# Four graph-network layers: graph-conv LSTM, batch-norm MLP, three-adjacency convolution, masked attention

A Trainium2 kernel in Tile, and a series of changes to it. Each change is traced through the code, then its result is given.

The kernel runs four graph-network layers over tokens in blocks of 512, and the last phase treats blocks in pairs with a period of 52.5 schedule units. There each closure is registered with a time, and one loop over `sorted(events, key=lambda e: e[:2])` issues them; equal times go in order of registration. TensorE does the transposes and products into eight PSUM banks of tag `ps`, VectorE and ScalarE evacuate them, GpSimd takes the `-0.5` power and the bias, and SyncE moves `x1` and the output. Pool `pc` gives two slots per tag unless `bufs=` says otherwise and pool `pc1` gives one, so the event times decide whether an old tile's last reader is issued before the next tile's first write. Semaphores between engines are generated from the order in which the code issues accesses.

## The inputs

The reference program's inputs, by name, type and shape:

~~~text
x: float32 [128, 64, 256]
adj: float32 [64, 64]
L0_gnn_Wg0: float32 [256, 256]
L0_gnn_bg0: float32 [256]
L0_gnn_Wg1: float32 [256, 256]
L0_gnn_bg1: float32 [256]
L0_gnn_Wih: float32 [4, 1024, 256]
L0_gnn_Whh: float32 [4, 1024, 256]
L0_gnn_bih: float32 [4, 1024]
L0_gnn_bhh: float32 [4, 1024]
L1_gnn_W1: float32 [512, 256]
L1_gnn_b1: float32 [512]
L1_gnn_g1: float32 [512]
L1_gnn_be1: float32 [512]
L1_gnn_W2: float32 [256, 512]
L1_gnn_b2: float32 [256]
L1_gnn_g2: float32 [256]
L1_gnn_be2: float32 [256]
L2_gnn_W: float32 [3, 256, 256]
L2_gnn_bias: float32 [256]
L3_gnn_Wqkv: float32 [256, 768]
L3_gnn_Wo: float32 [256, 256]
~~~

## The kernel

This version passes the check below. Parts that the changes do not touch are left out, as marked.

~~~python
from contextlib import ExitStack
import concourse.bass as bass
import concourse.tile as tile
from concourse import mybir
from concourse.bass import ts
from concourse.masks import make_identity
from concourse._compat import with_exitstack
F32 = mybir.dt.float32
AF = mybir.ActivationFunctionType
ALU = mybir.AluOpType
AX = mybir.AxisListType
P = 128
EPS = 1e-5
NEG = -1e30
@with_exitstack
def kernel_body(ctx: ExitStack, tc: tile.TileContext, a: dict, out: bass.AP):
    nc = tc.nc
    x = a["x"]
    B, T, D = x.shape
    NT = B * T
    KC = D // P
    SUP = 512
    NS = NT // SUP
    Q = SUP // P
    GRP = 2048
    NG = NT // GRP
    GB = GRP // T
    SG = GRP // SUP
    H1 = a["W1T"].shape[1]
    HC = H1 // P
    NL = a["WihT"].shape[0]
    G4 = a["WihT"].shape[2]
    NM = G4 // P
    assert T == 64 and D == 256 and NT % GRP == 0
    def rows(t):
        return t.rearrange("b t d -> (b t) d").rearrange("(s q p) d -> s p q d", p=P, q=Q)
    x_r, out_r = rows(x), rows(out)
    ctx.enter_context(tc.manual_schedule())
    const = ctx.enter_context(tc.tile_pool(name="const", bufs=1))
    psum = ctx.enter_context(tc.tile_pool(name="psum", bufs=8, space=bass.MemoryType.PSUM))
    lns = ctx.enter_context(tc.tile_pool(name="lns", bufs=3))
    dram = ctx.enter_context(tc.tile_pool(name="dram", bufs=1, space=bass.MemoryType.DRAM))
    hpool = ctx.enter_context(tc.tile_pool(name="hpool", bufs=1))
    lstm = ExitStack()
    lwb = lstm.enter_context(tc.tile_pool(name="lwb", bufs=1))
    def other_end(name, bufs):
        scope = ExitStack()
        return scope, scope.enter_context(tc.tile_pool(name=name, bufs=bufs, side="right"))
# ... lines 49 to 51 left out
    def bank():
        return psum.tile([P, 512], F32, tag="ps", name="ps")
    def load_const(name, src, shape, pool=const, queue=nc.sync):
        t = pool.tile(shape, F32, tag=name, name=name)
        queue.dma_start(t, src)
        return t
    def row_bcast(name, src, n, pool=const, queue=nc.sync):
        return load_const(name, bass.AP(tensor=src.tensor, offset=src.offset, ap=[[0, P], [1, n]]),
                          [P, n], pool, queue)
    def weight(name, src, pool=const, queue=nc.sync):
        k, m = src.shape
        return load_const(name, src.rearrange("(c p) m -> p c m", p=P), [P, k // P, m], pool, queue)
    ident = const.tile([P, P], F32, tag="ident", name="ident")
    make_identity(nc, ident)
    ones = first.tile([P, P], F32, tag="ones", name="ones")
    nc.gpsimd.memset(ones, 1.0)
    mhalf = const.tile([P, 8], F32, tag="mhalf", name="mhalf")
    nc.gpsimd.memset(mhalf, -0.5)
    def block_diag(name, src):
        t = first.tile([P, P], F32, tag=name, name=name)
        nc.vector.memset(t, 0.0)
        for r in range(0, P, T):
            nc.scalar.dma_start(t[r : r + T, r : r + T], src)
        return t
    adjT_bd = block_diag("adjT_bd", a["adjT"])
# ... lines 77 to 79 left out
    warm = const.tile([P, 1], F32, tag="warm", name="warm")
    nc.scalar.activation(warm, mhalf[:, 0:1], AF.Relu)
    con = {}
    def more_constants():
        con["wg1"] = weight("wg1", a["Wg1"], first)
        con["bg1"] = load_const("bg1", a["bg1"], [P, KC], first)
        con["bih"] = load_const("bih", a["bih"], [P, NL, NM])
        con["bhh"] = load_const("bhh", a["bhh"], [P, NL, NM])
        con["bn1"] = load_const("bn1", a["bn1"], [P, 3, HC])
        con["bn2"] = load_const("bn2", a["bn2"], [P, 3, KC])
        con["w1"] = weight("w1", a["W1T"])
    lbias = const.tile([P, NL, NM], F32, tag="lbias", name="lbias")
    rs_col = const.tile([P, 1], F32, tag="rs_col", name="rs_col")
    rsb = first.tile([P, D], F32, tag="rsb", name="rsb")
    rs_row = first.tile([P, P], F32, tag="rs_row", name="rs_row")
    ahT = const.tile([P, P], F32, tag="ahT", name="ahT")
    deg = const.tile([P, 4], F32, tag="deg", name="deg")
    adj3 = const.tile([P, 3, P], F32, tag="adj3", name="adj3")
    smask = const.tile([P, P], F32, tag="smask", name="smask")
    def row_sums():
        nc.vector.reduce_sum(rs_col, adj_bd, axis=AX.X)
        nc.vector.tensor_scalar_mul(rsb, bg0, rs_col)
        ps = bank()
        nc.tensor.matmul(ps[:, :P], ones, adjT_bd, start=True, stop=True)
        nc.vector.tensor_copy(rs_row, ps[:, :P])
    def adjacencies():
        nc.vector.tensor_add(lbias, con["bih"], con["bhh"])
        scr = first.tile([P, P], F32, tag="scr", name="scr")
# ... lines 108 to 116 left out
        dd = first.tile([P, P], F32, tag="dd", name="dd")
# ... lines 118 to 127 left out
    def normalize(dd):
        ps = bank()
        nc.tensor.matmul(ps[:, :P], ones, dd, start=True, stop=True)
        nc.vector.scalar_tensor_tensor(ahT, ahT, deg[:, 3:4], ps[:, :P], op0=ALU.mult, op1=ALU.mult)
    def bcast_q(t):
        return t[:, None, :].to_broadcast([P, Q, t.shape[1]])
    def norm_of(pool, src):
        st = pool.tile([P, Q, 6], F32, tag="ln_st", name="ln_st")
        mv = pool.tile([P, Q, 2], F32, tag="ln_mv", name="ln_mv")
        rn = pool.tile([P, 2, Q], F32, tag="ln_rn", name="ln_rn")
        for q in range(Q):
            nc.vector.bn_stats(st[:, q, :], src[:, q, :])
            nc.vector.bn_aggr(mv[:, q, :], st[:, q, :])
        nc.vector.tensor_scalar_add(rn[:, 0, :], mv[:, :, 1], EPS)
        nc.gpsimd.tensor_tensor(rn[:, 0, :], rn[:, 0, :], mhalf[:, :Q], ALU.pow)
        nc.vector.scalar_tensor_tensor(rn[:, 1, :], mv[:, :, 0], -1.0, rn[:, 0, :],
                                       op0=ALU.mult, op1=ALU.mult)
        return rn
    def normalize_relu(h, src, rn):
        for q in range(Q):
            nc.scalar.activation(h[:, q, :], src[:, q, :], AF.Relu,
                                 bias=rn[:, 1, q : q + 1], scale=rn[:, 0, q : q + 1])
    def layernorm_relu(pool, src, tag="ln_h", bufs=None):
        rn = norm_of(pool, src)
        h = pool.tile([P, Q, D], F32, tag=tag, name=tag, bufs=bufs)
        normalize_relu(h, src, rn)
        return h
    def aggregate(pool, h, mT, tag, bufs=None):
        g = pool.tile([P, KC, SUP], F32, tag=tag, name=tag, bufs=bufs)
        for c in range(KC):
            p_ = bank()
            for q in range(Q):
                nc.tensor.matmul(p_[:, ts(q, P)], h[:, q, ts(c, P)], mT, start=True, stop=True)
            nc.vector.tensor_copy(g[:, c, :], p_)
        return g
    def to_token_major(src, add, dst):
        for q2 in range(0, Q, 2):
            p_ = bank().rearrange("p (q d) -> p q d", q=2)
            for q in range(2):
                for c in range(KC):
                    nc.tensor.transpose(p_[:, q, ts(c, P)], src(c, q2 + q), ident)
            nc.vector.tensor_add(dst[:, q2 : q2 + 2, :], add[:, q2 : q2 + 2, :], p_)
    hT = [(hpool if g < NG - 1 else hlast).tile([P, KC, GRP], F32, tag=f"hT{g}", name=f"hT{g}")
          for g in range(NG)]
    def place(s):
        return hbuf[s // SG], (s % SG) * SUP
    def graphs(s, c):
        v = hT[s // SG][:, c, :].rearrange("p (t b) -> p b t", b=GB)
        b = (s % SG) * (SUP // T)
        return v[:, b : b + SUP // T, :]
    def pipelined(gens, skew, live=()):
        gens, live, r = list(gens), list(live), 0
        while gens or live:
            if gens and r % skew == 0:
                live.insert(0, gens.pop(0))
            live = [g for g in live if next(g, "end") != "end"]
            r += 1
    A11, A12, A21, A22, S1, S2, S4 = range(7)
    S3 = A21
    OF = (None, A11, A12, S4, A22, S1, S2, S3)
    def load_lstm(src, tag, pool):
        w = pool.tile([P, 7, 4, P], F32, tag=tag, name=tag)
        v = src.rearrange("(c p) (g h m) -> h c p g m", p=P, g=4, m=P)
        for h in range(2):
            for c in range(2):
                nc.sync.dma_start(w[:, 2 * h + c], v[h, c])
        return w
    def weight_sums(w):
        g = nc.gpsimd
        g.tensor_add(w[:, S1], w[:, A21], w[:, A22])
        g.tensor_sub(w[:, S2], w[:, S1], w[:, A11])
        g.tensor_sub(w[:, S3], w[:, A11], w[:, A21])
        g.tensor_sub(w[:, S4], w[:, A12], w[:, S2])
    GATES = (("i", 0, AF.Sigmoid), ("g", 2, AF.Tanh), ("f", 1, AF.Sigmoid), ("o", 3, AF.Sigmoid))
    with tc.tile_pool(name="pa", bufs=2) as pa, tc.tile_pool(name="pax", bufs=3) as pax:
        def graph_part(s):
            xt = pax.tile([P, Q, D], F32, tag="xt", name="xt")
# ... lines 205 to 223 left out
            h1 = pa.tile([P, Q, D], F32, tag="h1", name="h1")
# ... lines 225 to 236 left out
            for o in range(KC):
# ... lines 238 to 241 left out
                t = pa.tile([P, SUP], F32, tag="h2", name="h2")
# ... lines 243 to 250 left out
    x1d = [dram.tile([P, Q, D], F32, tag=f"x1d{s}", name=f"x1d{s}") for s in range(NS)]
    pb, front, early = [], ExitStack(), [None] * 3
    def zslot(s, c):
        g, c0 = place(s)
        return g[:, c, c0 : c0 + SUP] if c < KC else zb[s][:, c - KC, :]
    def yslot(s, o):
        n, c = {(0, 0): (0, 0), (1, 1): (0, 1), (1, 0): (1, 1), (0, 1): (1, 0)}[s % 2, o]
        return zslot(s - s % 2 + n, c)
    def first_product(s):
        xt = pb[0].tile([P, Q, D], F32, tag="xt", name="xt")
# ... lines 261 to 263 left out
        hs = pb[0].tile([P, KC * SUP], F32, tag="hs", name="hs")
# ... lines 265 to 269 left out
        nc.sync.dma_start(x1d[s], xt)
        rn = norm_of(lns, xt)
        if s < len(early):
            yield
        h = hs.rearrange("p (q d) -> p q d", q=Q)
        normalize_relu(h, xt, rn)
        yield
        ag = aggregate(pb[0], h, ahT, "ag", 2)
# ... lines 278 to 285 left out
        for o in range(HC):
            nc.vector.bn_stats(st1[:, o, s, :], zslot(s, o))
            if s == NS - 1 and o % 2:
                bn_coeffs(lns, co1, st1, o - 1, o + 1, con["bn1"], "bn1")
        yield
    lg = lstm.enter_context(tc.tile_pool(name="lg", bufs=1))
    lh1 = lstm.enter_context(tc.tile_pool(name="lh1", bufs=1))
    even_state = ExitStack()
    lh0 = even_state.enter_context(tc.tile_pool(name="lh0", bufs=1))
    events = []
    def at(t, fn, *args):
        events.append((t, len(events), fn, args))
    def wide(v):
        return v.rearrange("p (w b) -> p w b", b=GB)
    def cols(blk, c, p, j):
        g, w0, n = blk
        v = hT[g][:, c, :].rearrange("p (t b) -> p t b", b=GB)
        return v[:, w0 * p + j : (w0 + n - 1) * p + j + 1 : p, :]
    def pairs_of(p):
        nw = T // p
        per = 512 // GB
        nblk = -(-nw // per)
        cut = [i * nw // nblk for i in range(nblk + 1)]
        parts = [(w0, w1 - w0) for w0, w1 in zip(cut, cut[1:])]
        if nblk % 2 == 0 and nw % nblk == 0:
            return [[(g, *w) for w in parts[k : k + 2]] for g in range(NG)
                    for k in range(0, nblk, 2)]
        return [[(g + d, *w) for d in range(2)] for g in range(0, NG, 2) for w in parts]
    def input_sums(st, j):
        b = [[cols(blk, c, st["p"], j) for c in range(KC)] for blk in st["blk"]]
        t = st["tx"] = []
        for k in range(4):
            t.append(wide(lg.tile([P, 512], F32, tag=f"tx{k}", name="tx")[:, : st["N"]]))
            yield nc.vector.tensor_sub(t[k], *((b[1][0], b[0][0]), (b[1][1], t[0]),
                                               (b[1][1], b[1][0]), (b[0][1], t[1 % len(t)]))[k])
    def state(st, n, h_of_o, last, j):
        o, tanh_c = (r["G"] for r in h_of_o)
        if last:
            for c in range(KC):
                nc.vector.tensor_mul(cols(st["blk"][n], c, st["p"], j),
                                     wide(o[:, n, c, : st["N"]]), wide(tanh_c[:, n, c, : st["N"]]))
            return
        if n == 0:
            st["h"] = st["pool"].tile([P, 2, KC, 512], F32, tag="h", name="h")
        nc.vector.tensor_mul(st["h"][:, n, :, : st["N"]], o[:, n, :, : st["N"]],
                             tanh_c[:, n, :, : st["N"]])
    def state_sums(st, engine):
        N = st["N"]
        t = st["th"] = st["pool"].tile([P, 3, 512], F32, tag="th", name="th")
        h = st["h"][:, :, :, :N]
        yield engine.tensor_sub(t[:, 0, :N], h[:, 1, 0], h[:, 0, 0])
        yield engine.tensor_sub(t[:, 1, :N], h[:, 1, 1], t[:, 0, :N])
        yield engine.tensor_sub(h[:, 1, 0], h[:, 1, 1], h[:, 1, 0])
        yield engine.tensor_sub(t[:, 2, :N], h[:, 0, 1], t[:, 1, :N])
    def gate(t0, st, j, l, w, gi, fn):
        N = st["N"]
        blk, r = st["blk"], {}
        wih, whh = w
        def product(bank_, k):
            if bank_ not in r:
                r[bank_] = bank()
            first_ = (bank_, k) in (("a", 1), ("b", 5), ("c", 2))
            p_, tx = r[bank_], st["tx"]
            x_ = (cols(blk[0], 0, st["p"], j), cols(blk[0], 1, st["p"], j),
                  cols(blk[1], 1, st["p"], j), *(tx[i] if i < len(tx) else None for i in (3, 0, 1, 2)))[k - 1]
            nc.tensor.matmul(wide(p_[:, :N]), wih[0][:, OF[k], gi, :], x_,
                             start=first_, stop=(j == 0), skip_group_check=True)
            if j:
                h, th = st["h"], st["th"]
                h_ = (h[:, 0, 0, :N], h[:, 0, 1, :N], h[:, 1, 1, :N], th[:, 2, :N], th[:, 0, :N],
                      th[:, 1, :N], h[:, 1, 0, :N])[k - 1]
                nc.tensor.matmul(p_[:, :N], whh[0][:, OF[k], gi, :], h_,
                                 start=False, stop=True, skip_group_check=True)
        def slot(n, hc):
            return r["G"][:, n, hc, :N]
        def new():
            r["G"] = lg.tile([P, 2, KC, 512], F32, tag="gate", name="gate", bufs=5)
        def act(n, hc, bank_=None):
            m = gi * KC + hc
            to = r["G"][:, :, hc, :N] if n is None else slot(n, hc)
            nc.scalar.activation(to, r[bank_][:, :N] if bank_ else to, fn,
                                 bias=lbias[:, l, m : m + 1])
        def add(n, hc, bank_):
            nc.vector.tensor_add(slot(n, hc), slot(n, hc), r[bank_][:, :N])
        def copy(op, n, hc, bank_):
            op(slot(n, hc), r[bank_][:, :N])
        at(t0 - 0.01, new)
        for k, (bank_, pr) in {0: ("c", 2), 1: ("a", 1), 3: ("b", 5), 5: ("a", 6), 9: ("a", 7),
                               11: ("b", 3), 13: ("a", 4)}.items():
            at(t0 + k, product, bank_, pr)
        at(t0 + 2, copy, nc.scalar.copy, 0, 0, "a")
        at(t0 + 3.1, add, 0, 0, "c")
        at(t0 + 4, copy, nc.vector.tensor_copy, 1, 1, "b")
        at(t0 + 6, copy, nc.scalar.copy, 1, 0, "a")
        at(t0 + 10, add, 1, 1, "a")
        at(t0 + 11, act, 1, 1)
        at(t0 + 12, add, 1, 0, "b")
        at(t0 + 13.2, act, None, 0)
        at(t0 + 14.2, act, 0, 1, "a")
        return r, t0 + 15
    def both(fn, st, *tiles):
        def one(n):
            fn(*((t["G"] if isinstance(t, dict) and "G" in t else st["c"])[:, n, :, : st["N"]]
                 for t in tiles))
        return one
    def tanh_of(o_, c):
        nc.scalar.activation(o_, c, AF.Tanh)
    def step(t0, st, j, last, l, w, short_next):
# ... lines 394 to 396 left out
        for k in (-0.7, 0.1, 6.3, 7.1):
            at(t0 + k, next, sums)
        g, end, t = {}, {}, t0
        for name, gi, fn in GATES:
            if j or name != "f":
                g[name], end[name] = gate(t, st, j, l, w, gi, fn)
                t += 7
        if j == 0:
            def new_cell():
                st["c"] = st["pool"].tile([P, 2, KC, 512], F32, tag="cell", name="cell")
            e = end["g"]
            at(e - 0.01, new_cell)
            for n in range(2):
# ... lines 410 to 413 left out
        else:
# ... lines 415 to 417 left out
            keep_, plus_ = keep, plus
            e, when, h_at = end["f"], (0, 6 * u, 11 * u), t + 8.6
            if short_next:
                keep_ = both(nc.vector.tensor_mul, st, "c", g["f"], "c")
                plus_ = both(nc.vector.tensor_add, st, "c", "c", g["g"])
                when, h_at = (0.4, 11.0, 12.0), t + 14.3
            for n in range(2):
                at(end["g"] + 0.1 * n, mul, n)
                at(e + when[0] * n, (keep, keep_)[n], n)
                at(e + when[0] * n + 0.1, (plus, plus_)[n], n)
# ... lines 428 to 438 left out
    def load(l, which):
        src, tag = (a["WihT"], "wih") if which == 0 else (a["WhhT"], "whh")
        wt[l][which].append(load_lstm(src[l], tag, lwb if which or l % 2 else lwa))
    t = 0.0
    wt[0][0].append(wih0[0])
    for p in range(1, NL + 1):
# ... lines 445 to 452 left out
        for k in range(0, len(pairs), 2):
            sts = [{"blk": blk, "N": blk[0][2] * GB, "p": p, "pool": pool}
                   for blk, pool in zip(pairs[k : k + 2], (lh0, lh1))]
            for j in range(p):
                for st in sts:
                    if j and whh_due:
                        whh_due = False
                        at(t - 6, lambda l=l: weight_sums(wt[l][1][0]))
                    turn = j == p - 1 and 1 < p < NL and k + 2 >= len(pairs)
                    t = step(t, st, j, j == p - 1, l, wt[l], turn)
    t -= 28
    def make_room():
        even_state.close()
        odd_weights.close()
        pb.append(front.enter_context(tc.tile_pool(name="pb", bufs=3, side="right",
                                                   reuse_waits="tile")))
    def begin(s):
        early[s] = first_product(s)
        next(early[s])
# ... lines 472 to 479 left out
    def bn_coeffs(pool, co, stats, c0, c1, prm, name):
        n = c1 - c0
        mv = pool.tile([P, n, 2], F32, tag=f"{name}mv{c0}", name=f"{name}mv")
        for c in range(n):
            nc.vector.bn_aggr(mv[:, c, :], stats[:, c0 + c, :, :].rearrange("p s k -> p (s k)"))
        scale, shift, v = (co[:, k, c0:c1] for k in range(3))
        nc.vector.tensor_scalar_add(v, mv[:, :, 1], EPS)
        nc.gpsimd.tensor_tensor(v, v, mhalf[:, :n], ALU.pow)
        nc.vector.tensor_mul(scale, v, prm[:, 1, c0:c1])
        nc.vector.tensor_mul(shift, mv[:, :, 0], scale)
        nc.vector.tensor_sub(shift, prm[:, 2, c0:c1], shift)
    co1 = const.tile([P, 3, HC], F32, tag="co1", name="co1")
    co2 = const.tile([P, 3, KC], F32, tag="co2", name="co2")
    spare = ctx.enter_context(tc.tile_pool(name="spare", bufs=1, reuse_waits="tile"))
    hbuf = [spare.tile([P, KC, GRP], F32, tag="hS", name="hS"), *hT]
    with tc.tile_pool(name="pz", bufs=1, reuse_waits="tile") as pz:
        w2 = pz.tile([P, 7, 2, P], F32, tag="w2", name="w2")
# ... lines 497 to 500 left out
        zb = [pz.tile([P, HC - KC, SUP], F32, tag=f"z{s}", name=f"z{s}") for s in range(NS)]
        st1 = pz.tile([P, HC, NS, 6], F32, tag="st1", name="st1")
        st2 = pz.tile([P, KC, NS, 6], F32, tag="st2", name="st2")
# ... lines 504 to 509 left out
        late = ctx.enter_context(tc.tile_pool(name="late", bufs=1, side="right", reuse_waits="tile"))
        wl2 = [weight(f"wl2_{k}", a["W"][k], late) for k in range(3)]
        bl2 = row_bcast("bl2", a["bias"], D, late)
        wqk = late.tile([P, KC, D], F32, tag="wqk", name="wqk")
        aqk = late.tile([P, 7, P], F32, tag="aqk", name="aqk")
        wvo = late.tile([P, KC, D], F32, tag="wvo", name="wvo")
# ... lines 516 to 518 left out
        def second_product(i, tp):
            t0 = 7.0 * i
            tt, banks = {}, {}
            def z(n, c):
                return zslot(2 * i + n, c)
            def relu(n, c):
                if i == 0 and n == 1 and c % 2 == 0:
                    nc.vector.tensor_scalar(z(n, c), z(n, c), co1[:, 0, c : c + 1],
                                            co1[:, 1, c : c + 1], op0=ALU.mult, op1=ALU.add)
                    nc.vector.tensor_scalar_max(z(n, c), z(n, c), 0.0)
                else:
                    nc.scalar.activation(z(n, c), z(n, c), AF.Relu, bias=co1[:, 1, c : c + 1],
                                         scale=co1[:, 0, c : c + 1])
            def sums(name, k, engine):
                if name != "T3" and name not in tt:
                    tt[name] = tp.tile([P, 2, SUP], F32, tag=name, name=name)
                b11, b21, b12, b22 = (z(n, 2 * k + c) for n in range(2) for c in range(2))
                if name == "T1":
                    engine.tensor_sub(tt["T1"][:, k], b12, b11)
                elif name == "T2":
                    engine.tensor_sub(tt["T2"][:, k], b22, tt["T1"][:, k])
                elif name == "T3":
                    engine.tensor_sub(b12, b22, b12)
                else:
                    engine.tensor_sub(tt["T4"][:, k], b21, tt["T2"][:, k])
            def product(name, j, ks=(0, 1)):
                new = name not in banks
                if new:
                    banks[name] = bank()
                for k in ks:
                    x_ = (z(0, 2 * k), z(0, 2 * k + 1), z(1, 2 * k + 1),
                          *(tt[v][:, k] if v in tt else None for v in ("T4", "T1", "T2")),
                          z(1, 2 * k))[j - 1]
                    nc.tensor.matmul(banks[name], w2[:, OF[j], k, :], x_, start=(new and k == 0),
                                     stop=(k == 1), skip_group_check=True)
            def evict(to, o, name):
                nc.scalar.activation(to, banks[name], AF.Identity, bias=con["bn2"][:, 0, o : o + 1])
            def add(to, src, name):
                nc.vector.tensor_add(to, src, banks[name])
            def y(n, o):
                return yslot(2 * i + n, o)
            def stats(n, o):
                nc.vector.bn_stats(st2[:, o, 2 * i + n, :], y(n, o))
            def at(t, fn, *args):
                events.append((t0 + t, len(events), fn, args))
            for k, (n, c) in enumerate(((0, 1), (0, 0), (0, 3), (0, 2), (1, 0), (1, 2), (1, 1), (1, 3))):
                at((-6.3, -5.8, -5.3, -4.4, -3.9, -3.4, -2.4, -1.9)[k], relu, n, c)
# ... lines 566 to 568 left out
            for t, name, j in ((0, "c", 2), (1, "a", 1), (3, "b", 5), (5, "a", 6), (9, "a", 7),
                               (11, "b", 3), (13, "a", 4)):
                if i == 0 and t < 2:
                    at(t, product, name, j, (0,))
                    at(t + 1.1, product, name, j, (1,))
# ... lines 574 to 586 left out
        with tc.tile_pool(name="tp", bufs=2, reuse_waits="tile") as tp:
# ... lines 588 to 592 left out
        wT = late.tile([P, 3 * KC, D], F32, tag="wT", name="wT")
# ... lines 594 to 599 left out
        def weight_product(left, right, to):
            p_ = bank().rearrange("p (c m) -> p c m", c=KC)
            for c in range(KC):
                for d in range(KC):
                    nc.tensor.matmul(p_[:, c, :], wT[:, left * KC + d, ts(c, P)], right[:, d, :],
                                     start=(d == 0), stop=(d == KC - 1))
            nc.scalar.copy(to, p_)
        weight_product(0, wT[:, KC : 2 * KC, :], wqk)
        for o in range(2):
            for c in range(2):
                nc.gpsimd.tensor_copy(aqk[:, 2 * o + c, :], wqk[:, c, ts(o, P)])
        weight_sums(aqk)
    PERIOD, HALF = 52.5, SUP // 2
    NP = NS // 2
    with tc.tile_pool(name="pc", bufs=2, reuse_waits="tile") as pc, \
            tc.tile_pool(name="pc1", bufs=1, reuse_waits="tile") as pc1:
        events = []
        def rest(s, at, only_pair, t_T, t_n, t_G, t_W, t_h, t_QH, t_S, t_soft, t_E, t_O, end):
            first_, v = s == 0, {}
            y = [yslot(s, c) for c in range(KC)]
            def two(p_):
                return p_.rearrange("p (q d) -> p q d", q=2)
            def q2s(k):
                return slice(2 * k, 2 * k + 2)
            def load():
                v["x1"] = pc.tile([P, Q, D], F32, tag="x1", name="x1")
                nc.sync.dma_start(v["x1"], x1d[s])
            def affine(c):
                nc.vector.tensor_scalar(y[c], y[c], co2[:, 0, c : c + 1], co2[:, 1, c : c + 1],
                                        op0=ALU.mult, op1=ALU.add)
            def turn(k):
                if k == 0:
                    v["x2"] = pc.tile([P, Q, D], F32, tag="x2", name="x2", bufs=3)
                v["T"] = two(bank())
                for q in range(2):
                    for c in range(KC):
                        nc.tensor.transpose(v["T"][:, q, ts(c, P)], y[c][:, ts(2 * k + q, P)], ident)
            def turned(k):
                nc.vector.tensor_add(v["x2"][:, q2s(k)], v["x1"][:, q2s(k)], v["T"])
            def norm(src, tag, halves, t_rows, t_relu):
                def new():
                    v["st"] = pc.tile([P, Q, 6], F32, tag="ln_st", name="ln_st", bufs=4)
                    v["mv"] = pc.tile([P, Q, 2], F32, tag="ln_mv", name="ln_mv", bufs=4)
                    v["rn"] = pc.tile([P, 2, Q], F32, tag="ln_rn", name="ln_rn", bufs=4)
                    v[tag] = pc.tile([P, Q, D], F32, tag=tag, name=tag)
                def stats(q):
                    nc.vector.bn_stats(v["st"][:, q, :], v[src][:, q, :])
                    nc.vector.bn_aggr(v["mv"][:, q, :], v["st"][:, q, :])
                def root(qs):
                    rn = v["rn"][:, 0, qs]
                    nc.vector.tensor_scalar_add(rn, v["mv"][:, qs, 1], EPS)
                    nc.gpsimd.tensor_tensor(rn, rn, mhalf[:, : qs.stop - qs.start], ALU.pow)
                def shift(qs):
                    nc.vector.scalar_tensor_tensor(v["rn"][:, 1, qs], v["mv"][:, qs, 0], -1.0,
                                                   v["rn"][:, 0, qs], op0=ALU.mult, op1=ALU.mult)
                def relu(q):
                    nc.scalar.activation(v[tag][:, q, :], v[src][:, q, :], AF.Relu,
                                         bias=v["rn"][:, 1, q : q + 1], scale=v["rn"][:, 0, q : q + 1])
                at(t_rows[0] - 0.01, new)
                for q in range(Q):
                    at(t_rows[q // 2] + 0.6 * (q % 2), stats, q)
                for k, qs in enumerate((q2s(0), q2s(1)) if halves else (slice(0, Q),)):
                    at(t_relu[k] - 1.5, root, qs)
                    at(t_relu[k] - 0.1, shift, qs)
                    for q in range(qs.start, qs.stop):
                        at(t_relu[k] + 0.6 * (q - qs.start), relu, q)
            def biased():
                nc.gpsimd.tensor_add(v["x2"], v["x2"], bcast_q(bl2))
            def graphs3(c, k):
                if "ag" not in v:
                    v["ag"] = pc.tile([P, KC, 3, SUP], F32, tag="ag3", name="ag3")
                half = [bank()[:, : 6 * T].rearrange("p (q k n) -> p q k n", q=2, k=3)
                        for _ in range(2)]
                for q in range(2):
                    for b in range(2):
                        r = slice(b * T, (b + 1) * T)
                        nc.tensor.matmul(half[b][:, q], v["h2"][r, 2 * k + q, ts(c, P)], adj3[r, :, r],
                                         start=True, stop=True)
                for b in range(2):
                    copy = nc.vector.tensor_copy if b else nc.scalar.copy
                    to = v["ag"][:, c, :, 2 * k * P : (2 * k + 2) * P]
                    copy(to.rearrange("p k (q n) -> p q k n", q=2)[:, :, :, b * T : (b + 1) * T], half[b])
            def weigh(k):
                p_ = v["W"] = two(bank())
                for q in range(2):
                    for n in range(3 * KC):
                        c, m = divmod(n, 3)
                        nc.tensor.matmul(p_[:, q, :], v["ag"][:, c, m, ts(2 * k + q, P)],
                                         wl2[m][:, c, :], start=(n == 0), stop=(n == 3 * KC - 1))
            def weighed(k):
                if k == 0:
                    v["x3"] = pc.tile([P, Q, D], F32, tag="x3", name="x3", bufs=4)
                nc.vector.tensor_add(v["x3"][:, q2s(k)], v["x2"][:, q2s(k)], v["W"])
            def h3(c):
                if c == 0:
                    v["h3T"] = pc.tile([P, KC, SUP], F32, tag="h3T", name="h3T")
                p_ = bank()
                for q in range(Q):
                    nc.tensor.transpose(p_[:, ts(q, P)], v["h3"][:, q, ts(c, P)], ident)
                v["h", c] = p_
            def h3_copy(c):
                nc.vector.tensor_copy(v["h3T"][:, c, :], v["h", c])
            def b_(c, n):
                return v["h3T"][:, c, ts(n, HALF)]
            def qsum(k):
                if k == 1:
                    v["t"] = pc1.tile([P, 5, HALF], F32, tag="tq", name="tq")
                t = v["t"]
                nc.vector.tensor_sub(t[:, k], *(None, (b_(0, 1), b_(0, 0)), (b_(1, 1), t[:, 1]),
                                                (b_(1, 1), b_(0, 1)), (b_(1, 0), t[:, 2]))[k])
            def c_(o, n):
                return v["qk"][:, o, ts(n, HALF)]
            def qproduct(name, j):
                new = ("q", name) not in v
                if new:
                    v["q", name] = bank()[:, :HALF]
                if "qk" not in v:
                    v["qk"] = pc1.tile([P, KC, SUP], F32, tag="qk", name="qk")
                x_ = (b_(0, 0), b_(1, 0), b_(1, 1), *(v["t"][:, k] for k in (4, 1, 2, 3)))[j - 1]
                nc.tensor.matmul(v["q", name], aqk[:, OF[j], :], x_, start=new,
                                 stop=(name, j) in (("a", 4), ("b", 3), ("c", 2)), skip_group_check=True)
            def qcopy(o, n, name):
                nc.scalar.copy(c_(o, n), v["q", name])
            def qadd(o, n, name):
                nc.vector.tensor_add(c_(o, n), c_(o, n), v["q", name])
            def qdirect(o):
                if o == 0:
                    v["qk"] = pc1.tile([P, KC, SUP], F32, tag="qk", name="qk")
                p_ = bank()
                for c in range(KC):
                    nc.tensor.matmul(p_, wqk[:, c, ts(o, P)], v["h3T"][:, c, :],
                                     start=(c == 0), stop=(c == KC - 1))
                nc.scalar.copy(v["qk"][:, o, :], p_)
            def hv(q):
                if q == 0:
                    v["hw"] = pc.tile([P, Q, D], F32, tag="hw", name="hw")
                if q % 2 == 0:
                    v["H"] = two(bank())
                for c in range(KC):
                    nc.tensor.matmul(v["H"][:, q % 2, :], v["h3T"][:, c, ts(q, P)], wvo[:, c, :],
                                     start=(c == 0), stop=(c == KC - 1))
            def hv_copy(k):
                nc.scalar.copy(v["hw"][:, q2s(k)], v["H"])
            def scores():
                v["S"] = bank()
                for q in range(Q):
                    for c in range(KC):
                        nc.tensor.matmul(v["S"][:, ts(q, P)], v["qk"][:, c, ts(q, P)],
                                         v["h3T"][:, c, ts(q, P)], start=(c == 0), stop=(c == KC - 1))
            def masked():
                v["sc"] = pc1.tile([P, Q, P], F32, tag="sc", name="sc")
                nc.vector.scalar_tensor_tensor(v["sc"], v["S"].rearrange("p (q n) -> p q n", q=Q),
                                               D ** -0.5, bcast_q(smask), op0=ALU.mult, op1=ALU.add)
            def largest():
                v["mx"] = pc.tile([P, 3, Q], F32, tag="mx", name="mx")
                nc.vector.tensor_reduce(v["mx"][:, 0, :], v["sc"], AX.X, ALU.max, negate=True)
            def exps(q):
                nc.scalar.activation(v["sc"][:, q, :], v["sc"][:, q, :], AF.Exp,
                                     bias=v["mx"][:, 0, q : q + 1], accum_out=v["mx"][:, 1, q : q + 1])
            def turn_e(qs):
                if qs.start == 0:
                    v["eT"] = pc1.tile([P, SUP], F32, tag="eT", name="eT")
                v["E"] = bank()
                for q in range(qs.start, qs.stop):
                    nc.tensor.transpose(v["E"][:, ts(q, P)], v["sc"][:, q, :], ident)
            def turned_e(qs):
                c = slice(qs.start * P, qs.stop * P)
                nc.vector.tensor_copy(v["eT"][:, c], v["E"][:, c])
                nc.vector.reciprocal(v["mx"][:, 2, qs], v["mx"][:, 1, qs])
            def attend(k):
                v["O", k] = two(bank())
                for q in range(2):
                    nc.tensor.matmul(v["O", k][:, q, :], v["eT"][:, ts(2 * k + q, P)],
                                     v["hw"][:, 2 * k + q, :], start=True, stop=True)
            def attended(k):
                for q in range(2 * k, 2 * k + 2):
                    nc.vector.scalar_tensor_tensor(v["x3"][:, q, :], v["O", k][:, q % 2, :],
                                                   v["mx"][:, 2, q : q + 1], v["x3"][:, q, :],
                                                   op0=ALU.mult, op1=ALU.add)
                if end:
                    nc.sync.dma_start(out_r[s, :, q2s(k)], v["x3"][:, q2s(k)])
                elif k:
                    nc.sync.dma_start(out_r[s], v["x3"])
            at(t_T - 8, load)
            for c in range(KC):
                at(t_T - (2 if first_ else 9) + 0.6 * c, affine, c)
            for k in range(2):
                at(t_T + 0.1 * k, turn, k)
                at(t_T + 0.1 * k + 0.01, turned, k)
            if first_:
                norm("x2", "h2", True, (t_T + 0.455, t_T + 1.8), (t_T + 3.2, t_T + 4.6))
                at(t_T + 7, biased)
            else:
                norm("x2", "h2", False, (t_n, t_n + 1.2), (t_n + (11.9 if s % 2 and s > 1 else 4.1),))
                at(t_n + (14.5 if s % 2 else 9), biased)
            for k in range(4):
                at(t_G + 0.8 * k, graphs3, *((k % 2, k // 2) if first_ else (k // 2, k % 2)))
            for k in range(2):
                at(t_W[k], weigh, k)
                at(t_W[k] + 5.3, weighed, k)
            norm("x3", "h3", False, (t_W[0] + 5.8, t_W[1] + 5.8), (t_W[1] + 8.8,))
            for c in range(KC):
                at(t_h + 0.45 * c, h3, c)
                at(t_h + 0.45 * (c + 1), h3_copy, c)
            if not end:
                for k in range(1, 5):
                    at(t_h + (1.1 if s % 2 else 4.3) + 0.35 * k, qsum, k)
                u = 0.43
                for k, (name, j) in ((0, ("c", 2)), (1, ("a", 1)), (4, ("b", 5)), (5, ("a", 6)),
                                     (8, ("b", 3)), (9, ("a", 7)), (13, ("a", 4))):
                    at(t_QH + k * u, qproduct, name, j)
                for q, k in enumerate((2, 6, 10, 14)):
                    at(t_QH + k * u, hv, q)
                at(t_QH + 2 * u, qcopy, 0, 0, "a")
                at(t_QH + 3 * u, qadd, 0, 0, "c")
                at(t_QH + 5.1 * u, qcopy, 1, 1, "b")
                at(t_QH + 6.1 * u, qcopy, 0, 1, "a")
                at(t_QH + 8 * u, hv_copy, 0)
                at(t_QH + 10.1 * u, qadd, 1, 1, "a")
                at(t_QH + 10.2 * u, qadd, 0, 1, "b")
                at(t_QH + 14.1 * u, qcopy, 1, 0, "a")
                at(t_QH + 16 * u, hv_copy, 1)
            else:
                for o in range(KC):
                    at(t_QH[0] + 1.7 * o, qdirect, o)
                for q in range(Q):
                    at(t_QH[1 + q], hv, q)
                for k in range(2):
                    at(t_QH[2 + 2 * k] + 0.75, hv_copy, k)
            at(t_S, scores)
            at(t_S + 2, masked)
            at(t_soft, largest)
            for q in range(Q):
                at(t_soft + 0.7 + 0.6 * q, exps, q)
            for k, qs in enumerate((q2s(0), q2s(1)) if end else (slice(0, Q),)):
                at(t_E + 0.2 * k, turn_e, qs)
                at(t_E + 0.2 * k + 0.1, turned_e, qs)
            for k in range(2):
                at(t_O + 0.86 * k, attend, k)
                at(t_O + 0.86 * k + 0.9, attended, k)
        for i in range(NP):
            t0, first_, end = PERIOD * i, i == 0, i == NP - 1
            def at(t, fn, *args, t0=t0):
                events.append((t0 + t, len(events), fn, args))
            rest(2 * i, at, i, -8.6 if first_ else -40.2, -38.3, 0, (7.0, 12.6), 25.6, 32.6, 40.0, 42.7,
                 46.3 if end else 46.5, 50.4 if end else 48.85, False)
            if first_:
                at(-7.6, weight_product, 2, wo, wvo)
            rest(2 * i + 1, at, i, -3.0 if first_ else -27.6, 1.5 if first_ else -25.4, 12.3 if first_ else 3.5, (17.8, 26.5), 39.1,
                 (42.0, 45.4, 48.7, 49.6, 52.1) if end else 42.0, 46.7 if end else 50.6,
                 49.5 if end else 59.5, 53.0 if end else 64.7, 53.8 if end else 75.6, end)
        for _, _, fn, args in sorted(events, key=lambda e: e[:2]):
            fn(*args)
def kernel(x, adj, L0_gnn_Wg0, L0_gnn_bg0, L0_gnn_Wg1, L0_gnn_bg1, L0_gnn_Wih, L0_gnn_Whh,
           L0_gnn_bih, L0_gnn_bhh, L1_gnn_W1, L1_gnn_b1, L1_gnn_g1, L1_gnn_be1, L1_gnn_W2,
           L1_gnn_b2, L1_gnn_g2, L1_gnn_be2, L2_gnn_W, L2_gnn_bias, L3_gnn_Wqkv, L3_gnn_Wo):
    import numpy as np
    import concourse.bacc as bacc
    from concourse.bass_utils import run_bass_kernel_spmd as run
    def cols(v):
        v = np.asarray(v)
        v = v.reshape(*v.shape[:-1], -1, P)
        return np.moveaxis(v, -1, 0)
    laid = {
        "x": x, "adj": adj, "adjT": np.asarray(adj).T,
        "Wg0": L0_gnn_Wg0, "bg0": L0_gnn_bg0, "Wg1": L0_gnn_Wg1, "bg1": cols(L0_gnn_bg1),
        "WihT": np.asarray(L0_gnn_Wih).transpose(0, 2, 1),
        "WhhT": np.asarray(L0_gnn_Whh).transpose(0, 2, 1),
        "bih": cols(L0_gnn_bih), "bhh": cols(L0_gnn_bhh),
        "W1T": np.asarray(L1_gnn_W1).T, "W2T": np.asarray(L1_gnn_W2).T,
        "bn1": cols(np.stack([L1_gnn_b1, L1_gnn_g1, L1_gnn_be1])),
        "bn2": cols(np.stack([L1_gnn_b2, L1_gnn_g2, L1_gnn_be2])),
        "W": L2_gnn_W, "bias": L2_gnn_bias, "Wqkv": L3_gnn_Wqkv, "Wo": L3_gnn_Wo,
    }
    nc = bacc.Bacc("TRN2", target_bir_lowering=False, num_devices=1)
    arrays, aps = {}, {}
    for name, v in laid.items():
        v = np.ascontiguousarray(v)
        arrays[f"in_{name}_dram"] = v
        aps[name] = nc.dram_tensor(f"in_{name}_dram", v.shape, mybir.dt.from_np(v.dtype),
                                   kind="ExternalInput").ap()
    out = nc.dram_tensor("out_dram", x.shape, F32, kind="ExternalOutput").ap()
    with tile.TileContext(nc) as tc:
        kernel_body(tc, aps, out)
    r = run(nc, [arrays], core_ids=[0])
    return r.results[0]["out_dram"]
~~~

## The check

Each version is built for the chip and then run in the instruction-level simulator with its race detector on. The run must end, and the outputs must be finite and agree with the reference within bounds. A version can fail by a data race (a PSUM bank conflict among them), a semaphore race, a deadlock, NaN or inf, wrong values, a read of memory that it has not written, or a refusal by the build. The simulator fills memory that was never written with NaN and refuses most reads of bytes that still belong to an earlier tile. Tile gives a tile its slot at its first write; tiles of one tag take their slots in the order in which the code first writes them, while other ready work may be reordered; a deadlock over slots is found when the kernel is built.

## Change 1, to the kernel above

~~~diff
--- before.py
+++ after.py
@@ -614,7 +614,7 @@
     with tc.tile_pool(name="pc", bufs=2, reuse_waits="tile") as pc, \
             tc.tile_pool(name="pc1", bufs=1, reuse_waits="tile") as pc1:
         events = []
-        def rest(s, at, only_pair, t_T, t_n, t_G, t_W, t_h, t_QH, t_S, t_soft, t_E, t_O, end):
+        def rest(s, at, only_pair, t_T, t_G, t_W, t_h, t_QH, t_S, t_soft, t_E, t_O, end):
             first_, v = s == 0, {}
             y = [yslot(s, c) for c in range(KC)]
             def two(p_):
@@ -629,18 +629,18 @@
                                         op0=ALU.mult, op1=ALU.add)
             def turn(k):
                 if k == 0:
-                    v["x2"] = pc.tile([P, Q, D], F32, tag="x2", name="x2", bufs=3)
+                    v["x2"] = pc.tile([P, Q, D], F32, tag="x2", name="x2")
                 v["T"] = two(bank())
                 for q in range(2):
                     for c in range(KC):
                         nc.tensor.transpose(v["T"][:, q, ts(c, P)], y[c][:, ts(2 * k + q, P)], ident)
             def turned(k):
                 nc.vector.tensor_add(v["x2"][:, q2s(k)], v["x1"][:, q2s(k)], v["T"])
-            def norm(src, tag, halves, t_rows, t_relu):
+            def norm(t0, src, tag, halves, t_rows, t_relu):
                 def new():
-                    v["st"] = pc.tile([P, Q, 6], F32, tag="ln_st", name="ln_st", bufs=4)
-                    v["mv"] = pc.tile([P, Q, 2], F32, tag="ln_mv", name="ln_mv", bufs=4)
-                    v["rn"] = pc.tile([P, 2, Q], F32, tag="ln_rn", name="ln_rn", bufs=4)
+                    v["st"] = pc.tile([P, Q, 6], F32, tag="ln_st", name="ln_st")
+                    v["mv"] = pc.tile([P, Q, 2], F32, tag="ln_mv", name="ln_mv")
+                    v["rn"] = pc.tile([P, 2, Q], F32, tag="ln_rn", name="ln_rn")
                     v[tag] = pc.tile([P, Q, D], F32, tag=tag, name=tag)
                 def stats(q):
                     nc.vector.bn_stats(v["st"][:, q, :], v[src][:, q, :])
@@ -655,7 +655,7 @@
                 def relu(q):
                     nc.scalar.activation(v[tag][:, q, :], v[src][:, q, :], AF.Relu,
                                          bias=v["rn"][:, 1, q : q + 1], scale=v["rn"][:, 0, q : q + 1])
-                at(t_rows[0] - 0.01, new)
+                at(t0 - 0.01, new)
                 for q in range(Q):
                     at(t_rows[q // 2] + 0.6 * (q % 2), stats, q)
                 for k, qs in enumerate((q2s(0), q2s(1)) if halves else (slice(0, Q),)):
@@ -782,28 +782,28 @@
                     nc.sync.dma_start(out_r[s], v["x3"])
             at(t_T - 8, load)
             for c in range(KC):
-                at(t_T - (2 if first_ else 9) + 0.6 * c, affine, c)
+                at(t_T - 2 + 0.6 * c, affine, c)
             for k in range(2):
-                at(t_T + 0.1 * k, turn, k)
-                at(t_T + 0.1 * k + 0.01, turned, k)
+                at(t_T + 0.45 * k, turn, k)
+                at(t_T + 0.45 * k + 0.01, turned, k)
             if first_:
-                norm("x2", "h2", True, (t_T + 0.455, t_T + 1.8), (t_T + 3.2, t_T + 4.6))
+                norm(t_T, "x2", "h2", True, (t_T + 0.455, t_T + 2.6), (t_T + 2.5, t_T + 4.6))
                 at(t_T + 7, biased)
             else:
-                norm("x2", "h2", False, (t_n, t_n + 1.2), (t_n + (11.9 if s % 2 and s > 1 else 4.1),))
-                at(t_n + (14.5 if s % 2 else 9), biased)
+                norm(t_T, "x2", "h2", False, (t_T + 1.5, t_T + 2.8), (t_T + 6,))
+                at(t_T + 9, biased)
             for k in range(4):
                 at(t_G + 0.8 * k, graphs3, *((k % 2, k // 2) if first_ else (k // 2, k % 2)))
             for k in range(2):
                 at(t_W[k], weigh, k)
                 at(t_W[k] + 5.3, weighed, k)
-            norm("x3", "h3", False, (t_W[0] + 5.8, t_W[1] + 5.8), (t_W[1] + 8.8,))
+            norm(t_W[0], "x3", "h3", False, (t_W[0] + 5.8, t_W[1] + 5.8), (t_W[1] + 8.8,))
             for c in range(KC):
                 at(t_h + 0.45 * c, h3, c)
                 at(t_h + 0.45 * (c + 1), h3_copy, c)
             if not end:
                 for k in range(1, 5):
-                    at(t_h + (1.1 if s % 2 else 4.3) + 0.35 * k, qsum, k)
+                    at(t_h + 1.1 + 0.35 * k, qsum, k)
                 u = 0.43
                 for k, (name, j) in ((0, ("c", 2)), (1, ("a", 1)), (4, ("b", 5)), (5, ("a", 6)),
                                      (8, ("b", 3)), (9, ("a", 7)), (13, ("a", 4))):
@@ -825,7 +825,7 @@
                 for q in range(Q):
                     at(t_QH[1 + q], hv, q)
                 for k in range(2):
-                    at(t_QH[2 + 2 * k] + 0.75, hv_copy, k)
+                    at(t_QH[2 + 2 * k] + 0.9, hv_copy, k)
             at(t_S, scores)
             at(t_S + 2, masked)
             at(t_soft, largest)
@@ -841,13 +841,13 @@
             t0, first_, end = PERIOD * i, i == 0, i == NP - 1
             def at(t, fn, *args, t0=t0):
                 events.append((t0 + t, len(events), fn, args))
-            rest(2 * i, at, i, -8.6 if first_ else -40.2, -38.3, 0, (7.0, 12.6), 25.6, 32.6, 40.0, 42.7,
-                 46.3 if end else 46.5, 50.4 if end else 48.85, False)
+            rest(2 * i, at, i, -8.6 if first_ else -27.8, 0, (7.0, 12.6), 25.6, 32.6, 40.0, 42.7,
+                 49.6 if end else 46.5, 51.5 if end else 48.85, False)
             if first_:
                 at(-7.6, weight_product, 2, wo, wvo)
-            rest(2 * i + 1, at, i, -3.0 if first_ else -27.6, 1.5 if first_ else -25.4, 12.3 if first_ else 3.5, (17.8, 26.5), 39.1,
-                 (42.0, 45.4, 48.7, 49.6, 52.1) if end else 42.0, 46.7 if end else 50.6,
-                 49.5 if end else 59.5, 53.0 if end else 64.7, 53.8 if end else 75.6, end)
+            rest(2 * i + 1, at, i, -3.0 if first_ else -20.8, 12.3 if first_ else 3.5, (19.5, 26.5), 39.1,
+                 (42.0, 45.4, 48.3, 49.1, 50.3) if end else 42.0, 46.3 if end else 50.6,
+                 49.0 if end else 59.5, 53.4 if end else 64.7, 54.4 if end else 70.3, end)
         for _, _, fn, args in sorted(events, key=lambda e: e[:2]):
             fn(*args)
 def kernel(x, adj, L0_gnn_Wg0, L0_gnn_bg0, L0_gnn_Wg1, L0_gnn_bg1, L0_gnn_Wih, L0_gnn_Whh,
~~~

The change retimes the last phase, drops `t_n`, ties norm times to `t_T`, and leaves `x2`, `ln_st`, `ln_mv` and `ln_rn` two slots each. Two things are to be checked: whether `root` for each half at `s == 0` reads `mv` only after `stats` has written both its rows, and whether `turned(0)` reuses an `x2` slot only after `weighed(1)` two values of `s` earlier.

For `s == 0`, `stats(q)` is issued at `t_T` + 0.455, 1.055, 2.6 and 3.2. `root` reads rows 0 and 1 of `v["mv"]` at `t_relu[0] - 1.5`, which is `t_T` + 1.0, and rows 2 and 3 at `t_T` + 3.1. Each reads a row not yet written. `hv_copy(0)` of the last `s`, at 49.2, also follows `hv(2)` at 49.1. Both faults need a run; slots are settled at build, so they are not reached.

The two `x2` slots go to `s` = 0 and `s` = 1. `weighed(1)` of `s` = 0 comes at 17.9, so `turned(0)` of `s` = 2, at 52.5 - 27.8 + 0.01 = 24.71, takes that slot and holds it to 70.4. `turned(0)` of `s` = 3 comes at 52.5 - 20.8 + 0.01 = 31.71, but `weighed(1)` of `s` = 1 at 26.5 + 5.3 = 31.8.

Both are VectorE adds, and the Trainium skill's "PSUM — Partial Sum Buffer" calls that queue strict FIFO. `turned(0)` waits for a slot that only the add queued behind it can release, while the other slot stays held.

Verdict: it deadlocks.

Result: the version deadlocked.

~~~text
DeadlockException: Deadlock detected!
Tile x2_7097 (needed by I-7103, InstTensorTensor from kernel.py::638) is waiting for a slot of tag 'x2' (without tag= or offset=, a tile's tag is its name) of pool 'pc' (bufs=2); all of that tag's slots are held by x2_6857, x2_7028.
If the tiles on a line above must be live at the same time, raise bufs= for their tag or give some of them another tag.
  line 882, in kernel: with tile.TileContext(nc) as tc:
~~~

## Change 2, to the kernel above

~~~diff
--- before.py
+++ after.py
@@ -825,7 +825,7 @@
                 for q in range(Q):
                     at(t_QH[1 + q], hv, q)
                 for k in range(2):
-                    at(t_QH[2 + 2 * k] + 0.75, hv_copy, k)
+                    at(t_QH[2 + 2 * k] + 0.9, hv_copy, k)
             at(t_S, scores)
             at(t_S + 2, masked)
             at(t_soft, largest)
~~~

The change issues `hv_copy` 0.9 instead of 0.75 after the second `hv` of each half, in the branch for the last `s`. Two things are to be checked: whether `hv_copy(0)` still runs before `hv(2)` rebinds `v["H"]` to a new bank, and whether `hv_copy(1)` has filled its half of `hw` before `attend(1)` reads it.

The last `s` has `t_QH` = (42.0, 45.4, 48.7, 49.6, 52.1). `hv(1)` is issued at 48.7, `hv(2)` at 49.6, and `hv_copy(0)` now at 48.7 + 0.9. In double precision that sum and 49.6 are the same number, so the second sort key, `len(events)`, decides. The loop `at(t_QH[1 + q], hv, q)` registers all four `hv` events before the loop that registers `hv_copy`, so `hv(2)` goes first.

`hv(2)` executes `v["H"] = two(bank())` and writes only `v["H"][:, 0, :]` of the new bank. `hv_copy(0)` then copies the whole of `v["H"]`, 512 columns, of which `[:, 1, :]`, 256 columns, is filled by `hv(3)` at 52.1. The copy reads bytes that this bank tile has not written, and the bank with rows 0 and 1 is never copied.

`hv_copy(1)` comes at 52.1 + 0.9 = 53.0, after `hv(3)`, and `attend(1)` at 53.8 + 0.86 = 54.66, so that half of `hw` is filled in time. The run stops at the first copy.

Verdict: it reads memory that it has not written, or goes out of bounds.

Result: the version read memory that it had not written, or went out of bounds.

~~~text
RuntimeError: Attempt to read data for psum tensor ps_10006 (id: 1027) accessed memory that's potentially conflicting with
  - ps_9940 (line 53, id: 1019)
~~~

## Change 3, to the kernel above

~~~diff
--- before.py
+++ after.py
@@ -782,10 +782,10 @@
                     nc.sync.dma_start(out_r[s], v["x3"])
             at(t_T - 8, load)
             for c in range(KC):
-                at(t_T - (2 if first_ else 9) + 0.6 * c, affine, c)
+                at(t_T - 2 + 0.6 * c, affine, c)
             for k in range(2):
-                at(t_T + 0.1 * k, turn, k)
-                at(t_T + 0.1 * k + 0.01, turned, k)
+                at(t_T + 0.45 * k, turn, k)
+                at(t_T + 0.45 * k + 0.01, turned, k)
             if first_:
                 norm("x2", "h2", True, (t_T + 0.455, t_T + 1.8), (t_T + 3.2, t_T + 4.6))
                 at(t_T + 7, biased)
~~~

The change issues `affine` two units before `t_T` for every `s`, and spaces the two `turn` and `turned` pairs 0.45 apart instead of 0.1. Two things are to be checked: whether each `stats(q)` at `s == 0` follows the `turned` that writes its row of `x2`, and whether the moved `turn(1)` gets one of the eight `ps` banks without waiting on a reader issued after it.

At `s == 0` the first writers of `x2` are `turned(0)` at `t_T` + 0.01 for rows 0 and 1, and `turned(1)` at `t_T` + 0.46 for rows 2 and 3. `stats(0)` and `stats(1)` come at `t_T` + 0.455 and 1.055, `stats(2)` and `stats(3)` at 1.8 and 2.4. Each row is written before it is read. `v["T"]` is rebound at `t_T` + 0.45, after `turned(0)` has read it.

The `ps` tag has eight slots. For `s` = 0 and 1, `turn(1)` is issued at -8.15 and -2.55; `weight_product` at -7.6 empties its own bank, so no other stays open. For a later even `s` it comes at 12.75 on the previous pair's clock, where only the `weigh(1)` bank, 12.6 to 17.9, has a reader still to come. For a later odd `s` it comes at 25.35, after the last `attended` of the odd `s` two pairs earlier, at 24.86, and before `h3` at 25.6. At most one other bank of the eight is open.

`affine`, at `t_T` - 2 and - 1.4, still precedes `turn(0)` and takes no tile.

Verdict: it passes the check.

Result: the version passed the check.

## Change 4, to the kernel above

~~~diff
--- before.py
+++ after.py
@@ -629,7 +629,7 @@
                                         op0=ALU.mult, op1=ALU.add)
             def turn(k):
                 if k == 0:
-                    v["x2"] = pc.tile([P, Q, D], F32, tag="x2", name="x2", bufs=3)
+                    v["x2"] = pc.tile([P, Q, D], F32, tag="x2", name="x2")
                 v["T"] = two(bank())
                 for q in range(2):
                     for c in range(KC):
~~~

The change removes `bufs=3` from the `x2` tile, so the tag takes the two slots that pool `pc` gives by default. Two things are to be checked: whether `weighed(1)` of each even `s` is issued before `turned(0)` of `s + 2` writes the same `x2` slot, and whether the same order holds between each odd `s` and `s + 2`.

`turned(0)` makes the first write of `x2`, at `t_T` + 0.01, and `weighed(1)` makes the last read, at `t_W[1] + 5.3`. For `s` = 0 the read comes at 12.6 + 5.3 = 17.9. For `s` = 2 the write comes at 52.5 - 40.2 + 0.01 = 12.31, which is 5.59 units too early.

For `s` = 1 the read comes at 26.5 + 5.3 = 31.8, and for `s` = 3 the write comes at 52.5 - 27.6 + 0.01 = 24.91. The order is wrong here as well, but `s` = 2 is issued first and stops the build before `s` = 3 is reached.

At 12.31 both slots are taken, by `s` = 0 since -8.59 and by `s` = 1 since -2.99. `turned(0)` of `s` = 2 waits for one of them. The earlier release needs `weighed(1)` of `s` = 0, also a VectorE add and issued behind the waiting one; the Trainium skill's "PSUM — Partial Sum Buffer" calls that queue strict FIFO. The other release, at 31.8, lies behind it too. With zero of two slots free, the add waits on its own successor.

Verdict: it deadlocks.

Result: the version deadlocked.

~~~text
DeadlockException: Deadlock detected!
Tile x2_6936 (needed by I-6953, InstTensorTensor from kernel.py::638) is waiting for a slot of tag 'x2' (without tag= or offset=, a tile's tag is its name) of pool 'pc' (bufs=2); all of that tag's slots are held by x2_6812, x2_6853.
If the tiles on a line above must be live at the same time, raise bufs= for their tag or give some of them another tag.
  line 882, in kernel: with tile.TileContext(nc) as tc:
~~~

## Change 5, to the kernel above

~~~diff
--- before.py
+++ after.py
@@ -790,8 +790,8 @@
                 norm("x2", "h2", True, (t_T + 0.455, t_T + 1.8), (t_T + 3.2, t_T + 4.6))
                 at(t_T + 7, biased)
             else:
-                norm("x2", "h2", False, (t_n, t_n + 1.2), (t_n + (11.9 if s % 2 and s > 1 else 4.1),))
-                at(t_n + (14.5 if s % 2 else 9), biased)
+                norm("x2", "h2", False, (t_T + 1.5, t_T + 2.8), (t_T + 6,))
+                at(t_T + 9, biased)
             for k in range(4):
                 at(t_G + 0.8 * k, graphs3, *((k % 2, k // 2) if first_ else (k // 2, k % 2)))
             for k in range(2):
~~~

The change times the first norm and `biased` from `t_T` instead of `t_n` for every `s` but the first. Two things are to be checked: whether `biased` adds `bl2` to `x2` only after the last `relu` of that norm has read `x2`, and whether the new order of first writes to `ln_rn` lets each of its four slots be released before reuse.

With `halves` False, `relu(q)` is issued at `t_T` + 6 + 0.6 `q`, the last at `t_T` + 7.8. `biased` rewrites `x2` on GpSimd at `t_T` + 9, so all four ScalarE reads are issued before it, and the write is ordered after them as a write after reads. `weighed(0)`, which needs the biased `x2`, comes later: for `s` = 1 `biased` is at 6.0 and `weighed(0)` at 23.1.

An `ln_rn` tile is first written by `root` and last read by `relu(3)`. On one pair's clock the norm of the next even `s` holds a slot from 12.3 + 4.5 = 16.8 to 20.1, and the `x3` norm of the current even `s` from 19.9 to 23.2. The next odd `s` holds one from 29.4 to 32.7, and the current odd `x3` norm from 33.8 to 37.1.

The first pair opens with -6.9 to -3.4 for `s` = 0 and 1.5 to 4.8 for `s` = 1. At most two of the four slots are open together, so every reuse finds its slot's last `relu` already issued. The two `h2` slots are next written by `relu(0)` at 18.3 and 30.9, after their last `graphs3` reads at 2.4 and, for the odd `s`, at 14.7 in the first pair or 5.9 later.

Verdict: it passes the check.

Result: the version passed the check.

## Change 6, on top of change 3

~~~diff
--- before.py
+++ after.py
@@ -614,7 +614,7 @@
     with tc.tile_pool(name="pc", bufs=2, reuse_waits="tile") as pc, \
             tc.tile_pool(name="pc1", bufs=1, reuse_waits="tile") as pc1:
         events = []
-        def rest(s, at, only_pair, t_T, t_n, t_G, t_W, t_h, t_QH, t_S, t_soft, t_E, t_O, end):
+        def rest(s, at, only_pair, t_T, t_G, t_W, t_h, t_QH, t_S, t_soft, t_E, t_O, end):
             first_, v = s == 0, {}
             y = [yslot(s, c) for c in range(KC)]
             def two(p_):
@@ -629,7 +629,7 @@
                                         op0=ALU.mult, op1=ALU.add)
             def turn(k):
                 if k == 0:
-                    v["x2"] = pc.tile([P, Q, D], F32, tag="x2", name="x2", bufs=3)
+                    v["x2"] = pc.tile([P, Q, D], F32, tag="x2", name="x2")
                 v["T"] = two(bank())
                 for q in range(2):
                     for c in range(KC):
@@ -790,8 +790,8 @@
                 norm("x2", "h2", True, (t_T + 0.455, t_T + 1.8), (t_T + 3.2, t_T + 4.6))
                 at(t_T + 7, biased)
             else:
-                norm("x2", "h2", False, (t_n, t_n + 1.2), (t_n + (11.9 if s % 2 and s > 1 else 4.1),))
-                at(t_n + (14.5 if s % 2 else 9), biased)
+                norm("x2", "h2", False, (t_T + 1.5, t_T + 2.8), (t_T + 6,))
+                at(t_T + 9, biased)
             for k in range(4):
                 at(t_G + 0.8 * k, graphs3, *((k % 2, k // 2) if first_ else (k // 2, k % 2)))
             for k in range(2):
@@ -803,7 +803,7 @@
                 at(t_h + 0.45 * (c + 1), h3_copy, c)
             if not end:
                 for k in range(1, 5):
-                    at(t_h + (1.1 if s % 2 else 4.3) + 0.35 * k, qsum, k)
+                    at(t_h + 1.1 + 0.35 * k, qsum, k)
                 u = 0.43
                 for k, (name, j) in ((0, ("c", 2)), (1, ("a", 1)), (4, ("b", 5)), (5, ("a", 6)),
                                      (8, ("b", 3)), (9, ("a", 7)), (13, ("a", 4))):
@@ -841,13 +841,13 @@
             t0, first_, end = PERIOD * i, i == 0, i == NP - 1
             def at(t, fn, *args, t0=t0):
                 events.append((t0 + t, len(events), fn, args))
-            rest(2 * i, at, i, -8.6 if first_ else -40.2, -38.3, 0, (7.0, 12.6), 25.6, 32.6, 40.0, 42.7,
-                 46.3 if end else 46.5, 50.4 if end else 48.85, False)
+            rest(2 * i, at, i, -8.6 if first_ else -27.8, 0, (7.0, 12.6), 25.6, 32.6, 40.0, 42.7,
+                 49.6 if end else 46.5, 51.5 if end else 48.85, False)
             if first_:
                 at(-7.6, weight_product, 2, wo, wvo)
-            rest(2 * i + 1, at, i, -3.0 if first_ else -27.6, 1.5 if first_ else -25.4, 12.3 if first_ else 3.5, (17.8, 26.5), 39.1,
-                 (42.0, 45.4, 48.7, 49.6, 52.1) if end else 42.0, 46.7 if end else 50.6,
-                 49.5 if end else 59.5, 53.0 if end else 64.7, 53.8 if end else 75.6, end)
+            rest(2 * i + 1, at, i, -3.0 if first_ else -20.6, 12.3 if first_ else 3.5, (19.5, 26.5), 39.1,
+                 (42.0, 45.4, 48.3, 49.1, 50.3) if end else 42.0, 46.3 if end else 50.6,
+                 49.0 if end else 59.5, 53.4 if end else 64.7, 54.4 if end else 70.3, end)
         for _, _, fn, args in sorted(events, key=lambda e: e[:2]):
             fn(*args)
 def kernel(x, adj, L0_gnn_Wg0, L0_gnn_bg0, L0_gnn_Wg1, L0_gnn_bg1, L0_gnn_Wih, L0_gnn_Whh,
~~~

The change drops `t_n`, gives `x2` two slots, times the first norm from `t_T`, moves even `qsum` earlier and retimes both `rest` calls. Two things are to be checked: whether `turned(0)` writes an `x2` slot only after `weighed(1)` of `s - 2`, and whether the last pair's odd `masked` can get the single `sc` slot that the even `turn_e` must first read.

`weighed(1)` is the last reader of `x2`, at 12.6 + 5.3 = 17.9 for an even `s` and 26.5 + 5.3 = 31.8 for an odd one. On the same clock `turned(0)` of `s + 2` comes at 52.5 - 27.8 + 0.01 = 24.71 and 52.5 - 20.6 + 0.01 = 31.91. Both follow the release, the odd one by 0.11, so two slots are enough.

In the last pair the even `masked` takes the `sc` slot at 42.0, and its last reader is `turn_e` at 49.6. The odd `masked` comes at 46.3 + 2 = 48.3, so VectorE waits there. `turn_e` is TensorE work, and the Trainium skill's "Trainium Architecture — The Big Picture" gives each engine its own instruction stream.

From 48.3 on, TensorE has only `hv(1)` and `hv(2)` ahead of `turn_e`; they read `h3T`, copied by 40.0, and `wvo`. The even `exps` end at 45.2, and `S`, both `H` banks and `E` use four of eight. Nothing there needs VectorE work behind `masked`, so the slot frees. The single `eT` slot is read last by the even `attend(1)` at 52.36, before the odd `turned_e` at 53.5, and `h2` is next written at 30.7 and 37.9, after its `graphs3` reads have ended by 14.7.

Verdict: it passes the check.

Result: the version passed the check.

## Change 7, on top of change 3

~~~diff
--- before.py
+++ after.py
@@ -787,11 +787,11 @@
                 at(t_T + 0.45 * k, turn, k)
                 at(t_T + 0.45 * k + 0.01, turned, k)
             if first_:
-                norm("x2", "h2", True, (t_T + 0.455, t_T + 1.8), (t_T + 3.2, t_T + 4.6))
+                norm("x2", "h2", True, (t_T + 0.455, t_T + 2.6), (t_T + 2.5, t_T + 4.6))
                 at(t_T + 7, biased)
             else:
-                norm("x2", "h2", False, (t_n, t_n + 1.2), (t_n + (11.9 if s % 2 and s > 1 else 4.1),))
-                at(t_n + (14.5 if s % 2 else 9), biased)
+                norm("x2", "h2", False, (t_T + 1.5, t_T + 2.8), (t_T + 6,))
+                at(t_T + 9, biased)
             for k in range(4):
                 at(t_G + 0.8 * k, graphs3, *((k % 2, k // 2) if first_ else (k // 2, k % 2)))
             for k in range(2):
@@ -803,7 +803,7 @@
                 at(t_h + 0.45 * (c + 1), h3_copy, c)
             if not end:
                 for k in range(1, 5):
-                    at(t_h + (1.1 if s % 2 else 4.3) + 0.35 * k, qsum, k)
+                    at(t_h + 1.1 + 0.35 * k, qsum, k)
                 u = 0.43
                 for k, (name, j) in ((0, ("c", 2)), (1, ("a", 1)), (4, ("b", 5)), (5, ("a", 6)),
                                      (8, ("b", 3)), (9, ("a", 7)), (13, ("a", 4))):
~~~

The change retimes the norm of `s == 0`, ties the other first norms and `biased` to `t_T`, and gives `qsum` one offset for all `s`. Two things are to be checked: whether each `root` at `s == 0` is issued after both `stats` calls whose `mv` rows it reads, and whether `qsum(1)` of an even `s` follows `h3_copy` of both halves of `h3T`.

At `s == 0` the `stats` calls are issued at `t_T` + 0.455 and 1.055 for rows 0 and 1, and at `t_T` + 2.6 and 3.2 for rows 2 and 3. `root` is registered at `t_relu[k] - 1.5`, which gives `t_T` + 2.5 - 1.5 = `t_T` + 1.0 for the first half and `t_T` + 3.1 for the second.

The first `root` executes `nc.vector.tensor_scalar_add(rn, v["mv"][:, qs, 1], EPS)` over rows 0 and 1. At that point only `stats(0)` has run its `bn_aggr`; `stats(1)` comes 0.055 later. Row 1 of this fresh `ln_mv` tile holds whatever lay in those bytes earlier, and the read is refused. The second `root` has the same fault, 0.1 ahead of `stats(3)`, but is issued 2.1 units later.

For an even `s`, `h3_copy` comes at 26.05 and 26.5, and `qsum(1)` at 25.6 + 1.1 + 0.35 = 27.05, so both halves of `h3T` are in place. On a chip the first `root` would also be wrong, since row 1 is scaled from a stale variance.

Verdict: it reads memory that it has not written, or goes out of bounds.

Result: the version read memory that it had not written, or went out of bounds.

~~~text
RuntimeError: Attempt to read data for sbuf tensor ln_mv_6818 (id: 685) accessed memory that's potentially conflicting with
  - z3_5349 (line 501, id: 550)
~~~

## Change 8, on top of change 6

~~~diff
--- before.py
+++ after.py
@@ -782,10 +782,10 @@
                     nc.sync.dma_start(out_r[s], v["x3"])
             at(t_T - 8, load)
             for c in range(KC):
-                at(t_T - 2 + 0.6 * c, affine, c)
+                at(t_T - (2 if first_ else 9) + 0.6 * c, affine, c)
             for k in range(2):
-                at(t_T + 0.45 * k, turn, k)
-                at(t_T + 0.45 * k + 0.01, turned, k)
+                at(t_T + 0.1 * k, turn, k)
+                at(t_T + 0.1 * k + 0.01, turned, k)
             if first_:
                 norm("x2", "h2", True, (t_T + 0.455, t_T + 1.8), (t_T + 3.2, t_T + 4.6))
                 at(t_T + 7, biased)
~~~

The change issues `affine` nine units before `t_T` for all but the first `s`, and brings the two `turn` and `turned` pairs to 0.1 apart. Two things are to be checked: whether `turned(0)` still writes its `x2` slot after `weighed(1)` of `s - 2`, and whether the earlier `affine` finds `co2` and its `yslot` already written.

`turned(0)` stays at `t_T` + 0.01, since the new spacing moves only `k` = 1. For an even `s + 2` that is 52.5 - 27.8 + 0.01 = 24.71 against `weighed(1)` of `s` at 17.9, and for an odd one 52.5 - 20.6 + 0.01 = 31.91 against 31.8. The two `x2` slots are released in time. `turn(1)` at `t_T` + 0.1 rebinds `v["T"]` after `turned(0)` has read it, and `turned(1)` at `t_T` + 0.11 precedes `stats(2)`.

`affine` now comes at `t_T` - 9 and - 8.4 for `s` > 0; the earliest is `s` = 1 at -12.0. The list begins at `events = []`, after the whole `pz` block, and holds only the closures of `rest` and one `weight_product`. None of them writes `co2`, and only `affine` writes `y`, so a move inside the list cannot pass the code that fills either.

Against other blocks `y` is private: the table in `yslot` sends the four pairs of `s % 2` and `o` to four different slots. The only other reader in the list, `turn` of the same `s`, still follows by 8.4 units or more when `s` > 0.

Verdict: it passes the check.

Result: the version passed the check.
